# A change to a kernel

A Trainium2 kernel in raw Bass. Each change is traced through the code before it is run; then its result is given, and at the end why.

## The inputs

The reference program's inputs, by name, type and shape:

~~~text
L0_attn_x: float32 [4, 512, 256]
L0_attn_wq: float32 [256, 256]
L0_attn_wk: float32 [64, 256]
L0_attn_wv: float32 [64, 256]
L0_attn_wo: float32 [256, 256]
L0_ffn_SU_ug: float32 [256]
L0_ffn_SU_dp: float32 [1024]
L0_ffn_Wscale_ug: float32 [2048]
L0_ffn_Wscale_dp: float32 [256]
L0_ffn_W_up: float32 [1024, 256]
L0_ffn_W_gate: float32 [1024, 256]
L0_ffn_W_down: float32 [256, 1024]
L1_attn_weight_qkv: float32 [768, 256]
L1_attn_weight_out: float32 [256, 256]
L1_ffn_gate_weight: float32 [64, 256]
L1_ffn_e_score_correction_bias: float32 [64]
L1_ffn_gate_proj: float32 [64, 176, 256]
L1_ffn_up_proj: float32 [64, 176, 256]
L1_ffn_down_proj: float32 [64, 256, 176]
~~~

## The kernel

This version passes the check below. Parts that the changes do not touch are left out, as marked.

~~~python
import numpy as np
from contextlib import ExitStack
import concourse.bass as bass
from concourse import mybir
F32 = mybir.dt.float32
BF16 = mybir.dt.bfloat16
FP16 = mybir.dt.float16
U32 = mybir.dt.uint32
I32 = mybir.dt.int32
ALU = mybir.AluOpType
ACT = mybir.ActivationFunctionType
AX = mybir.AxisListType
P = 128
B, T, D = 4, 512, 256
TOK = B * T
NT = TOK // P
TPB = T // P
KD = D // P
EPS = 1e-5
H0, HKV, HD = 32, 8, 8
REP = H0 // HKV
QK = H0 * HD + HKV * HD
QKV = QK + HKV * HD
SCALE0 = HD ** -0.5
NP_ = 3
# ... lines 26 to 30 left out
NI0 = INTER0 // P
H1, DH1 = 16, 16
SCALE1 = DH1 ** -0.5
NE, TOPK, NG, TOPG = 64, 8, 8, 4
# ... lines 35 to 41 left out
NLOAD = NBLK + 4
# ... lines 43 to 50 left out
def sbuf(ctx, nc, name, shape, dt=F32):
    return ctx.enter_context(nc.sbuf_tensor(name, shape, dt))
def psum(ctx, nc, name, shape, dt=F32):
    return ctx.enter_context(nc.psum_tensor(name, shape, dt))
def sems(ctx, nc, *names):
    return [ctx.enter_context(nc.semaphore(n)) for n in names]
def prime(eng, *semaphores):
    for s in semaphores:
        eng.sem_inc(s, 1)
def apart(eng, sem):
    eng.sem_inc(sem, 1)
class Chain:
    def __init__(self, eng, sem):
        self.eng, self.sem, self.base, self.n = eng, sem, 0, 0
    def did(self, ins):
        ins.then_inc(self.sem, 1)
        self.n += 1
    def last(self):
        self.eng.wait_ge(self.sem, self.base + self.n)
    def step(self, ins):
        self.did(ins)
        self.last()
    def enter(self, i, per):
        self.start = self.n
        self.base = i * per
    def leave(self, count, per):
        assert self.n - self.start == per, (self.n - self.start, per)
        self.base, self.n = 0, self.start + count * per
def layer0(nc, t, x_sb, yn):
    ctx = ExitStack()
    with ctx:
# ... lines 82 to 91 stand in the diff
        causal = sbuf(ctx, nc, "a_causal", [P, P], BF16)
        mask = sbuf(ctx, nc, "a_mask", [P, T])
        w_qkv = sbuf(ctx, nc, "a_w_qkv", [P, KD, QKV])
# ... lines 95 to 103 stand in the diff
        mv = sbuf(ctx, nc, "a_mv", [P, NT, 2])
        var = sbuf(ctx, nc, "a_var", [P, NT])
        std = sbuf(ctx, nc, "a_std", [P, NT])
        rstd = sbuf(ctx, nc, "a_rstd", [P, NT])
        xnT = sbuf(ctx, nc, "a_xnT", [P, NX, KD, HALF])
        qk = sbuf(ctx, nc, "a_qk", [P, 2, QK])
# ... lines 110 to 117 stand in the diff
        qT = sbuf(ctx, nc, "a_qT", [RQ, NQ, HKV, T], BF16)
        kT = sbuf(ctx, nc, "a_kT", [RQ, 2, HKV, T], BF16)
        masked = sbuf(ctx, nc, "a_masked", [P, 2, T], BF16)
        headmax = sbuf(ctx, nc, "a_headmax", [P, 2, HKV, TPB])
        negmaxT = sbuf(ctx, nc, "a_negmaxT", [HKV * TPB, P])
        m_rest = sbuf(ctx, nc, "a_m_rest", [HKV * TPB, P])
        m_parts = sbuf(ctx, nc, "a_m_parts", [HKV * TPB, 2, NP_, P], BF16)
        probs = sbuf(ctx, nc, "a_probs", [P, HKV, 1280])
        y_raw = sbuf(ctx, nc, "a_y_raw", [P, T])
        rden = sbuf(ctx, nc, "a_rden", [P, TPB, 4])
        spare = probs[:, :, :].rearrange("p g c -> p (g c)")
        w_raw = spare[:, 0:4096].rearrange("p (k m i) -> p k m i", k=KD, m=2)
        wd_raw = spare[:, 4096:6144].rearrange("p (j d) -> p j d", d=D)
# ... lines 131 to 136 stand in the diff
        ps_t = psum(ctx, nc, "a_ps_t", [P, TPB, P])
        ps_f = psum(ctx, nc, "a_ps_f", [P, 512])
        ps_r = psum(ctx, nc, "a_ps_r", [P, 512])
        ps_parts = ps_r[:, :].bitcast(BF16).rearrange("p (m c) -> p m c", c=P)
        ps_h = (ps_f[:, :], ps_t[:, :, :].rearrange("p a c -> p (a c)"))
        (id_in, const_in, mask_in, ones_in, had_in, wgu_in, wd_in, wqkv_in, scale_in, dve_step, pool_step,
         had_ready, had_copied, down_had, down_copied, w_ready, v_clear, var_ready, std_ready, rstd_ready,
# ... lines 144 to 157 stand in the diff
        k_loaded = sems(ctx, nc, "a_k_loaded0", "a_k_loaded1")
        block = ctx.enter_context(nc.Block())
        UNITS = [[(0, 0)], [(3, 0), (1, P)], [(2, 0)]]
# ... lines 161 to 168 stand in the diff
        def parts_at(s):
            f = (s - 2) // 8 + EARLY - 1
            return f if s % 8 == 2 and f < NT else None
# ... lines 172 to 184 stand in the diff
            def store(f):
# ... lines 186 to 214 stand in the diff
                    sp.dma_start(qT[MROW + p:MROW + p + 1, n % NQ].rearrange("p g s -> p (g s)"),
# ... lines 216 to 222 stand in the diff
                if n:
                    load_maximum(n - 1)
                if n + TPB < NT:
# ... lines 226 to 238 stand in the diff
            q3 = qk[:, f % 2, :].rearrange("p (h c) -> p h c", c=HD)
            q4 = qk[:, f % 2, :].rearrange("p (h c r) -> p h c r", c=HD // 2, r=2)
            b4 = rot_b[:, :].rearrange("p (h c r) -> p h c r", c=HD // 2, r=2)
            cos = rope[:, f % TPB, 0:1, :].to_broadcast([P, QK // HD, HD])
            sin = rope[:, f % TPB, 1:2, :].rearrange("p a (c r) -> p a c r", r=2)
            ch.did(E.tensor_tensor(rot[:, :].rearrange("p (h c) -> p h c", c=HD), q3, cos, ALU.mult))
            for r in range(2):
                ch.did(E.tensor_tensor(b4[:, :, :, r], q4[:, :, :, 1 - r],
                                       sin[:, :, :, r].to_broadcast([P, QK // HD, HD // 2]), ALU.mult))
            ch.last()
# ... lines 249 to 297 stand in the diff
                    pool.wait_ge(m_in, (n - 1) * NP_ * 16)
                mp = m_parts[:, n % 2]
                nc.gpsimd.tensor_copy(mp[:, 0, :], negmaxT[:, :]).then_inc(m_split, 1)
                pool.wait_ge(m_split, n * NP_ + 1)
                nc.gpsimd.tensor_tensor(m_rest[:, :], negmaxT[:, :], mp[:, 0, :], ALU.subtract)\
                  .then_inc(m_rested, 1)
                pool.wait_ge(m_rested, n + 1)
                nc.gpsimd.tensor_copy(mp[:, 1, :], m_rest[:, :]).then_inc(m_split, 1)
                pool.wait_ge(m_split, n * NP_ + 2)
# ... lines 307 to 314 stand in the diff
                    split(n - 1)
                if f + 1 < NT:
                    normalize_x(nc.gpsimd, f + 1, xn_pool)
                if f < NT:
# ... lines 319 to 343 stand in the diff
                if n >= NX:
                    act.wait_ge(gu_ready, (n - NX + 1) * NI0)
                ps = ps_s[:, f % 2, 0:D] if f < EARLY else ps_r[:, 0:D]
                nc.scalar.activation(xnT[:, n % NX, :, f % 2 * P:(f % 2 + 1) * P],
                                     ps.rearrange("p (k c) -> p k c", k=KD), ACT.Copy).then_inc(xT_copied, 1)
            def copy_qkv(f):
                act.wait_ge(qkv_ready, f + 1)
                if f >= 2:
                    act.wait_ge(*rotated(f - 2))
                if f // TPB >= NV:
                    act.wait_ge(pv_done, (f // TPB - NV + 1) * 8)
                ps = ps_e[:, f % 2, :] if f < EARLY else ps_r[:, :]
                nc.scalar.activation(qk[:, f % 2, :], ps[:, 0:QK], ACT.Copy).then_inc(qkv_copied, 1)
                nc.scalar.activation(v_pad[:, f % (NV * TPB), :, 0:HD],
                                     ps[:, QK:QKV].rearrange("p (g d) -> p g d", d=HD),
                                     ACT.Copy).then_inc(qkv_copied, 1)
            def copy_parts(f):
                act.wait_ge(partsT_ready, f + 1)
# ... lines 362 to 384 stand in the diff
                nc.scalar.activation(w_gu[:, m, w, h * 512:(h + 1) * 512], ps_h[c % 2], ACT.Copy,
# ... lines 386 to 391 stand in the diff
                act.wait_ge(gu_ready, n * NI0 + i + 1)
                if n * NI0 + i >= 2:
                    act.wait_ge(h_ready, n * NI0 + i - 1)
                nc.scalar.activation(th[:, i % 2, :], ps_f[:, 0:HALF], ACT.Tanh,
                                     scale=half_g[:, i:i + 1]).then_inc(th_ready, 1)
            act.wait_ge(half_ready, 1)
            for s in range(END):
# ... lines 399 to 402 left out
                if y is not None:
                    act.wait_ge(pv_done, y + 1)
                    if y:
                        act.wait_ge(yT_ready, y)
                    nc.scalar.activation(y_raw[:, :], ps_y[:, :], ACT.Copy).then_inc(y_copied, 1)
                i = s - LAG
                if 0 <= i < HEADS:
# ... lines 410 to 416 stand in the diff
                        nc.scalar.activation(probs[:, i % HKV, UCOL[u]:UCOL[u + 1]],
                                             ps_e[:, (i * 3 + u) % 2, 0:w],
                                             ACT.Exp, scale=SCALE0).then_inc(exp_done, 1)
                f = front_at(s, 1)
# ... lines 421 to 429 left out
        def _(dve):
            V = nc.vector
            ch = Chain(dve, dve_step)
            def statistics(b0, b1):
                for f in range(b0 * TPB, b1 * TPB):
                    if f % TPB == 0:
                        dve.wait_ge(x_in[f // TPB], 16)
                    ch.did(V.bn_stats(stats[:, f, :], x_sb[:, f, :]))
                ch.last()
                for f in range(b0 * TPB, b1 * TPB):
                    ch.did(V.bn_aggr(mv[:, f, :], stats[:, f, :]))
                ch.last()
                s = slice(b0 * TPB, b1 * TPB)
                V.tensor_scalar(var[:, s], mv[:, s, 1], EPS, None, ALU.add).then_inc(var_ready, 1)
            def invert(b0, b1, n):
                s = slice(b0 * TPB, b1 * TPB)
# ... lines 446 to 468 stand in the diff
                if n >= 2:
                    dve.wait_ge(max_done, n - 1)
                for q, c in MUNITS[u]:
                    w = (q + 1) * P
# ... lines 473 to 476 left out
            def normalize(y):
                dve.wait_ge(yT_ready, y + 1)
                y4 = ps_t[:, :, :].rearrange("p a (j c) -> p a j c", c=VW)
                V.reciprocal(rden[:, :, :], y4[:, :, :, HD]).then_inc(den_ready, 1)
                dve.wait_ge(den_ready, y + 1)
# ... lines 482 to 484 left out
                V.tensor_tensor(o[:, :, G, :, h, :], y4[:, :, :, 0:HD],
                                rden[:, :, :].rearrange("p a (j c) -> p a j c", c=1)
                                .to_broadcast([P, TPB, 4, HD]), ALU.mult).then_inc(norm_done, 1)
            def gate(n, i):
                dve.wait_ge(th_ready, n * NI0 + i + 1)
                V.scalar_tensor_tensor(th[:, i % 2, :], th[:, i % 2, :], 1.0, ps_f[:, 0:HALF],
                                       ALU.add, ALU.mult).then_inc(g_ready, 1)
                if n and i == 0:
                    dve.wait_ge(down_ready, n * 2)
                dve.wait_ge(g_ready, n * NI0 + i + 1)
                V.scalar_tensor_tensor(hT[:, i, :], ps_f[:, HALF:2 * HALF], half_gu[:, i:i + 1],
                                       th[:, i % 2, :], ALU.mult, ALU.mult).then_inc(h_ready, 1)
            def add(n, i):
                f = n * 2 + i
                dve.wait_ge(down_ready, f + 1)
                V.tensor_tensor(x_sb[:, f, :], x_sb[:, f, :], ps_f[:, 0:D], ALU.add).then_inc(added, 1)
            for s in range(END):
# ... lines 502 to 504 left out
                if s % HKV == 1 and s > HKV and s // HKV <= STEPS:
                    n = s // HKV - 1
                    dve.wait_ge(mT_ready, n + 1)
                    if n:
                        dve.wait_ge(m_split, n * NP_)
# ... lines 510 to 514 left out
                if n is not None:
                    if c < NI0:
                        gate(n, c)
                    elif c % 2:
                        add(n, (c - NI0) // 2)
# ... lines 520 to 534 stand in the diff
                ps = ps_s[:, f % 2, :] if f < EARLY else ps_r[:, :]
                for k in range(KD):
                    ins = nc.tensor.transpose(ps[:, k * P:(k + 1) * P], yn[:, f, k * P:(k + 1) * P],
                                              ident[:, :])
                ins.then_inc(xT_ready, 1)
            def project(f):
# ... lines 541 to 545 left out
                    pe.wait_ge(staged, f)
                ps = ps_e[:, f % 2, :] if f < EARLY else ps_r[:, :]
                for k in range(KD):
                    ins = nc.tensor.matmul(ps[:, 0:QKV], xnT[:, f // 2 % NX, k, f % 2 * P:(f % 2 + 1) * P],
# ... lines 550 to 577 stand in the diff
            pe.wait_ge(wd_in, 16)
            wd = wd_raw.rearrange("p (c a) d -> p c (a d)", c=4)
            for c in range(4):
                if c >= 2:
                    pe.wait_ge(down_copied, c - 1)
                nc.tensor.matmul(ps_h[c % 2], had[:, 2, :], wd[:, c, :], start=True, stop=True)\
                  .then_inc(down_had, 1)
            pe.wait_ge(wgu_in, 32)
            pe.wait_ge(const_in, 48)
            for c in range(8):
                m, w, h = c // 4, c // 2 % 2, c % 2
                if c < 2:
                    pe.wait_ge(down_copied, 3 + c)
# ... lines 591 to 599 left out
            transpose_x(TPB)
            project(TPB)
            pe.wait_ge(ones_in, 32)
            def max_scores(i, u):
# ... lines 604 to 610 stand in the diff
                if x >= 2:
                    pe.wait_ge(max_done, x - 1)
                else:
                    pe.wait_ge(xT_copied, EARLY)
# ... lines 615 to 620 left out
            def key_scores(i, u):
                n, g = divmod(i, HKV)
                b = n // REP
                if g == 0 and u == 0:
                    pe.wait_ge(m_in, (n + 1) * NP_ * 16)
# ... lines 626 to 628 left out
                else:
                    pe.wait_ge(qkv_copied, EARLY * 2)
# ... lines 631 to 636 left out
                ins.then_inc(st_ready, 1)
            def values(y, u):
                n, G = divmod(y, 2)
                b = n // REP
                if u == 0:
                    if y:
                        pe.wait_ge(y_copied, y)
# ... lines 644 to 653 left out
            def transpose_y(y):
                pe.wait_ge(y_copied, y + 1)
                if y:
                    pe.wait_ge(norm_done, y)
# ... lines 658 to 661 left out
                ins.then_inc(yT_ready, 1)
            def transpose_max(n):
                pe.wait_ge(max_done, (n + 1) * HKV * 3)
# ... lines 665 to 667 left out
                if y > 0:
                    pe.wait_ge(norm_done, min(y, 2 * STEPS))
                if n:
                    pe.wait_ge(neg_ready, n)
                nc.tensor.transpose(ps_t[0:HKV * TPB, 0, :],
                                    headmax[:, n % 2].rearrange("p g a -> p (g a)"),
                                    ident[:, :]).then_inc(mT_ready, 1)
            def gate_up(n, i):
                if n * NI0 + i:
                    pe.wait_ge(h_ready, n * NI0 + i)
# ... lines 678 to 688 left out
            def down(n, i, part):
                f = n * 2 + i
                if part == 0:
                    pe.wait_ge(h_ready, (n + 1) * NI0)
# ... lines 693 to 699 stand in the diff
                if part:
                    ins.then_inc(down_ready, 1)
            for s in range(END):
# ... lines 703 to 737 left out
def layer1_front(nc, t, x_sb, yn, xT, logits):
    ctx = ExitStack()
    with ctx:
        ident = sbuf(ctx, nc, "c_ident", [P, P])
# ... lines 742 to 747 left out
        var = sbuf(ctx, nc, "c_var", [P, NT])
        std = sbuf(ctx, nc, "c_std", [P, NT])
# ... lines 750 to 754 left out
        (w_in, step, yT_ready, yT_copied, o_ready, x_added, var_ready, std_ready, rstd_ready, xn_ready,
         xn_stored, xT_ready, xT_copied, r_ready, r_copied) = sems(
# ... lines 757 to 761 left out
        def _(sp):
            sp.dma_start(ident[:, :], t["ident"]).then_inc(w_in, 16)
# ... lines 764 to 770 left out
        def _(pool):
            for n in range(NT):
                pool.wait_ge(rstd_ready, n // TPB + 1)
                nc.gpsimd.tensor_scalar(xn[:, n, :], x_sb[:, n, :], mv[:, n, 0:1], rstd[:, n:n + 1],
                                        ALU.subtract, ALU.mult).then_inc(xn_ready, 1)
        @block.scalar
        def _(act):
            def copy_yT(n):
                act.wait_ge(yT_ready, n + 1)
                if n >= 2:
                    act.wait_ge(o_ready, n - 1)
                nc.scalar.activation(yT[:, n % 2, :], ps_yT[:, n % 2, 0:D], ACT.Copy).then_inc(yT_copied, 1)
            def root(b):
                act.wait_ge(var_ready, b + 1)
                nc.scalar.activation(std[:, b * TPB:(b + 1) * TPB], var[:, b * TPB:(b + 1) * TPB],
                                     ACT.Sqrt).then_inc(std_ready, 1)
            def copy_xT(n):
                act.wait_ge(xT_ready, n + 1)
                nc.scalar.activation(xT[:, n, :], ps_xT[:, n % 2, 0:D], ACT.Copy).then_inc(xT_copied, 1)
            def copy_r(n):
                act.wait_ge(r_ready, n + 1)
                nc.scalar.activation(logits[:, n, :], ps_r[:, n % 2, 0:NE], ACT.Copy).then_inc(r_copied, 1)
# ... lines 793 to 806 left out
        def _(dve):
            ch = Chain(dve, step)
            V = nc.vector
            for b in range(B):
# ... lines 811 to 825 left out
                V.tensor_scalar(var[:, s], mv[:, s, 1], EPS, None, ALU.add).then_inc(var_ready, 1)
                dve.wait_ge(std_ready, b + 1)
                V.reciprocal(rstd[:, s], std[:, s]).then_inc(rstd_ready, 1)
        @block.tensor
        def _(pe):
            pe.wait_ge(w_in, 48)
            def transpose_y(n):
# ... lines 833 to 837 left out
                ins.then_inc(yT_ready, 1)
# ... lines 839 to 875 left out
def layer1_routing(nc, t, logits, xT, qkv1, block_expert, expert_f, inv, dst, last):
    ctx = ExitStack()
    with ctx:
        NOH, POOL = 10, 5
        w_qkv = sbuf(ctx, nc, "d_w_qkv", [P, KD, 3 * D])
# ... lines 881 to 895 left out
        row = sbuf(ctx, nc, "d_row", [P, NLOAD])
# ... lines 897 to 940 left out
        def _(sp):
# ... lines 942 to 956 left out
            sp.dma_start(t["blocks"].rearrange("(c p) -> p c", p=P), be_i[:, :],
                         allow_slow_non_contiguous=True).then_inc(be_out, 16)
            sp.dma_start(t["blocks_f"].rearrange("(c p) -> p c", p=P), be[:, :],
                         allow_slow_non_contiguous=True).then_inc(be_out, 16)
# ... lines 961 to 968 left out
        def _(pool):
# ... lines 970 to 975 left out
        def _(act):
# ... lines 977 to 982 left out
        def _(dve):
# ... lines 984 to 1049 left out
            src = 0
            for k in range(6):
# ... lines 1052 to 1054 left out
                src = 1 + k % 2
# ... lines 1056 to 1095 left out
        def _(pe):
# ... lines 1097 to 1112 left out
            for a in range(2):
# ... lines 1114 to 1116 left out
                last = (a + 1) * half - 1
# ... lines 1118 to 1131 left out
            rest = {24: (14, 0), 48: (14, 1), 72: (15, 0), 96: (15, 1)}
# ... lines 1133 to 1141 left out
def layer1_experts(nc, t, x_sb, qkv1, block_expert, expert_f, inv, dst, last):
    ctx = ExitStack()
    with ctx:
        NS, NW, NY, NQ = 8, 8, 4, 4
        LEAD, NF = 2, 6
        PAIRS = B * (B + 1) // 2
        ident = sbuf(ctx, nc, "e_ident", [P, P])
# ... lines 1149 to 1179 left out
        x_in = sems(ctx, nc, *(f"e_x_in{i}" for i in range(NS)))
# ... lines 1181 to 1184 left out
        (dve_step, summed, x_done_a, x_done_b, stored) = sems(
            ctx, nc, "e_dve_step", "e_summed", "e_x_done_a", "e_x_done_b", "e_stored")
# ... lines 1187 to 1201 left out
        def part(j):
            n, x = divmod(j, BPN)
            if x < 4 * B:
                return n, x // 4, x % 4
            x -= 4 * B + 1
            if x < 0:
                return n, B - 1, 5
            return (n, x // 7, 6 + x % 7) if x < 7 * B else (n, 0, None)
        @block.sync
        def _(sp):
# ... lines 1212 to 1240 left out
        def _(pool):
# ... lines 1242 to 1261 left out
        def _(act):
# ... lines 1263 to 1268 left out
            def copy_y(j):
# ... lines 1270 to 1273 left out
                nc.scalar.activation(y[:, j % NY, :], ps_y[:, 0:D], ACT.Copy,
                                     scale=weight[:, j % NQ:j % NQ + 1]).then_inc(y_copied, 1)
            for j in range(NBLK + 2):
# ... lines 1277 to 1283 left out
                if k == 5:
                    act.wait_ge(s_ready, n * B + B)
                    nc.scalar.activation(e1[:, :, :], s1[:, :, :], ACT.Exp,
                                         scale=SCALE1).then_inc(e_ready, 1)
# ... lines 1288 to 1294 left out
        def _(dve):
# ... lines 1296 to 1300 left out
            def weigh(j):
# ... lines 1302 to 1305 left out
                V.scalar_tensor_tensor(pick[:, :], iota[:, :], expert_f[:, j:j + 1],
                                       x[:, j % NS, D:ROW], ALU.is_equal, ALU.mult,
                                       accum_out=weight[:, j % NQ:j % NQ + 1]).then_inc(weighed, 1)
            def gate(j):
# ... lines 1310 to 1312 left out
                V.tensor_tensor(h[:, j % 2, :], sg[:, j % 2, :], ps_gu[:, j % 2, INTER1:2 * INTER1],
                                ALU.mult).then_inc(h_ready, 1)
# ... lines 1315 to 1319 left out
            def attention(n, l, k):
# ... lines 1321 to 1333 left out
                if k == 3:
                    ch.step(V.tensor_reduce(mx[:, :], s.rearrange("p m h -> p h m"),
                                            AX.X, ALU.max))
                    V.tensor_tensor(s, s,
                                    mx[:, :].rearrange("p (a h) -> p a h", a=1).to_broadcast([P, m, H1]),
                                    ALU.subtract).then_inc(s_ready, 1)
# ... lines 1340 to 1353 left out
                if k == 8:
                    V.tensor_reduce(y1[:, :], prod[:, 0:m, :].rearrange("p m d -> p d m"),
                                    AX.X, ALU.add).then_inc(y1_ready, 1)
# ... lines 1357 to 1381 left out
        def _(pe):
            pe.wait_ge(const_in, 48)
            def transpose_x(j):
                pe.wait_ge(x_in[j % NS], (j // NS + 1) * 16)
# ... lines 1386 to 1393 left out
            def gate_up(j, expert):
                pe.wait_ge(xT_copied, j + 1)
                pe.wait_ge(w_ready, expert + 1)
# ... lines 1397 to 1410 left out
            def down(j, expert):
                pe.wait_ge(hT_copied, j + 1)
                if j:
                    pe.wait_ge(y_copied, j)
# ... lines 1415 to 1422 left out
            for j in range(NBLK + 2):
# ... lines 1424 to 1435 left out
                if k == 9:
                    pe.wait_ge(y1_ready, n * B + l + 1)
# ... lines 1438 to 1440 left out
                    ins.then_inc(yT_ready, 1)
                if k == 10:
                    pe.wait_ge(yT_copied, n * B + l + 1)
# ... lines 1444 to 1457 left out
def kernel_program(nc, t):
    ctx = ExitStack()
    with ctx:
        x_sb = sbuf(ctx, nc, "x_sb", [P, NT, D])
# ... lines 1462 to 1465 left out
        dst = sbuf(ctx, nc, "dst", [P, NLOAD], U32)
        block_expert = sbuf(ctx, nc, "block_expert", [1, 2 * P], I32)
        expert_f = sbuf(ctx, nc, "expert_f", [P, 2 * P])
        last = sbuf(ctx, nc, "last", [1, NE], I32)
# ... lines 1470 to 1474 left out
def constants():
# ... lines 1476 to 1481 left out
    causal = np.where(np.arange(P)[None, :] > np.arange(P)[:, None], -3e38, 0.0)
    c["mask"] = np.concatenate([np.zeros((P, T - P)), causal], axis=1).astype(np.float32)
    c["causal"] = causal.T.astype(np.dtype("bfloat16"))
    before = np.arange(P)[:, None] < np.arange(P)[None, :]
# ... lines 1486 to 1504 left out
def kernel(**inputs):
    import numpy as _np
    import concourse.bacc as _bacc
    from concourse import mybir as _mybir
    from concourse.bass_utils import run_bass_kernel_spmd as _run
# ... lines 1510 to 1524 stand in the diff
    given["e_down"] = a["L1_ffn_down_proj"].reshape(NE, D, 2, HI1).transpose(0, 3, 2, 1)
    nc = _bacc.Bacc("TRN2", target_bir_lowering=False, num_devices=1)
    arrays, t = {}, {}
    for name, v in given.items():
        arrays[name] = _np.ascontiguousarray(v)
# ... lines 1530 to 1537 left out
~~~

## The check

Each version is built for the chip and then run in the instruction-level simulator with its race detector on. The run must end, and the outputs must be finite and agree with the reference within bounds. A version can fail by a data race, a semaphore race, a deadlock, NaN or inf, wrong values, a read of memory that it has not written, or a refusal by the build. The simulator fills memory that was never written with NaN and refuses most reads of bytes that still belong to an earlier tile.

## Change 1, to the kernel above

~~~diff
--- before.py
+++ after.py
@@ -82,10 +82,11 @@
         HEADS = B * H0 // REP * REP
         STEPS = HEADS // HKV
         LAG, END = 12, HEADS + 12 + 5
-        EARLY = TPB + 1
+        EARLY, OWN = TPB + 1, TPB
+        FFN0 = 4
         HALF = T // 2
         NQ, NV, NX = 3, 3, 3
-        STEPS_R = 10
+        STEPS_R, NS_ = 7, NP_ * 2 + 2
         RQ = MROW + NP_
         ident = sbuf(ctx, nc, "a_ident", [P, P])
         identb = sbuf(ctx, nc, "a_identb", [P, P], BF16)
@@ -95,9 +96,8 @@
         rope = sbuf(ctx, nc, "a_rope", [P, TPB, 2, HD])
         w_gu = sbuf(ctx, nc, "a_w_gu", [P, KD, 2, INTER0])
         w_down = sbuf(ctx, nc, "a_w_down", [P, NI0, D])
-        su_ug = sbuf(ctx, nc, "a_su_ug", [P, KD])
-        su_dp = sbuf(ctx, nc, "a_su_dp", [P, NI0])
-        ws_ug = sbuf(ctx, nc, "a_ws_ug", [P, 2, NI0])
+        scales = sbuf(ctx, nc, "a_scales", [P, KD + 3 * NI0])
+        warm = sbuf(ctx, nc, "a_warm", [P, 1])
         half_g = sbuf(ctx, nc, "a_half_g", [P, NI0])
         half_gu = sbuf(ctx, nc, "a_half_gu", [P, NI0])
         stats = sbuf(ctx, nc, "a_stats", [P, NT, 6])
@@ -110,8 +110,8 @@
         rot = sbuf(ctx, nc, "a_rot", [P, QK])
         rot_b = sbuf(ctx, nc, "a_rot_b", [P, QK])
         rest = sbuf(ctx, nc, "a_rest", [P, QK])
-        parts = sbuf(ctx, nc, "a_parts", [P, 2, NP_ * QK], BF16)
-        stage = sbuf(ctx, nc, "a_stage", [P, 2, NP_ * 2 + 2, P], BF16)
+        parts = sbuf(ctx, nc, "a_parts", [P, 2, NS_ * P], BF16)
+        stage = sbuf(ctx, nc, "a_stage", [P, 2, NS_, P], BF16)
         v_pad = sbuf(ctx, nc, "a_v_pad", [P, NV * TPB, HKV, VW])
         th = sbuf(ctx, nc, "a_th", [P, 2, HALF])
         hT = sbuf(ctx, nc, "a_hT", [P, NI0, HALF])
@@ -131,6 +131,8 @@
         wd_a = spare[:, 6144:8192].rearrange("p (j d) -> p j d", d=D)
         had = spare[:, 8192:8576].rearrange("p (a c) -> p a c", c=P)
         ws_dp = spare[:, 8576:8832]
+        su_ug, su_dp = scales[:, 0:KD], scales[:, KD:KD + NI0]
+        ws_ug = scales[:, KD + NI0:KD + 3 * NI0].rearrange("p (m i) -> p m i", m=2)
         ps_s = psum(ctx, nc, "a_ps_s", [P, 2, 512])
         ps_e = psum(ctx, nc, "a_ps_e", [P, 2, 512])
         ps_y = psum(ctx, nc, "a_ps_y", [P, 512])
@@ -144,14 +146,14 @@
          xn_dve, xn_pool, xT_ready, xT_copied, qkv_ready, qkv_copied, parts_dve, parts_pool,
          partsT_ready, staged, gu_ready, th_ready, g_ready, h_ready, down_ready, added,
          max_ready, max_done, mT_ready, neg_ready, m_rested, m_split, m_in, st_ready, exp_done, pv_done,
-         y_copied, yT_ready, den_ready, norm_done, rot_dve, rot_pool, half_ready) = sems(
+         y_copied, yT_ready, den_ready, norm_done, rot_dve, rot_pool, half_ready, warm_set, pad_set) = sems(
             ctx, nc, *("a_" + s for s in (
                 "id_in const_in mask_in ones_in had_in wgu_in wd_in wqkv_in scale_in dve_step pool_step "
                 "had_ready had_copied down_had down_copied w_ready v_clear var_ready std_ready rstd_ready "
                 "xn_dve xn_pool xT_ready xT_copied qkv_ready qkv_copied parts_dve parts_pool "
                 "partsT_ready staged gu_ready th_ready g_ready h_ready down_ready added "
                 "max_ready max_done mT_ready neg_ready m_rested m_split m_in st_ready exp_done pv_done "
-                "y_copied yT_ready den_ready norm_done rot_dve rot_pool half_ready").split()))
+                "y_copied yT_ready den_ready norm_done rot_dve rot_pool half_ready warm_set pad_set").split()))
         x_in = sems(ctx, nc, *(f"a_x_in{b}" for b in range(B)))
         q_loaded = sems(ctx, nc, *(f"a_q_loaded{i}" for i in range(NQ)))
         stored = sems(ctx, nc, "a_stored0", "a_stored1")
@@ -161,8 +163,8 @@
         UCOL = [0, 512, 1024, 1280]
         MUNITS = [[(3, 0)], [(2, 0), (0, 3 * P)], [(1, 0)]]
         def ffn_at(s):
-            n, c = divmod(s, 16)
-            return (n, c) if 0 <= s < 16 * 2 * B and c < 12 else (None, None)
+            n, c = divmod(s - FFN0, 16)
+            return (n, c) if 0 <= n < 2 * B and c < 12 else (None, None)
         def front_at(s, c):
             f = s // 8 + EARLY
             return f if s >= 0 and s % 8 == c and f < NT else None
@@ -172,13 +174,31 @@
         def group_at(s, c):
             n = s - LAG - 4 - c
             return n // 4 if n >= 0 and n % 4 == 0 and n < HEADS else None
+        def part_rows(b, h0, h1):
+            return t["qk_parts"][b].rearrange("m p s -> (m p) s")[h0 * NP_ * HD:h1 * NP_ * HD]
+        def load_k(eng, b):
+            if b >= 2:
+                eng.wait_ge(st_ready, (b - 1) * 32 * 3)
+            for j in range(NP_):
+                for i in range(NP_):
+                    r = (j * NP_ + i) * HD
+                    eng.dma_start(kT[r:r + HD, b % 2],
+                                  part_rows(b, H0, H0 + HKV).rearrange("(h j d) s -> j d h s", j=NP_, d=HD)[j])\
+                       .then_inc(k_loaded[b % 2], 16)
         @block.sync
         def _(sp):
+            def load_x(b):
+                sp.dma_start(x_sb[:, TPB * b:TPB * (b + 1), :],
+                             t["x"][T * b:T * (b + 1), :].rearrange("(i p) d -> p i d", p=P))\
+                  .then_inc(x_in[b], 16)
+            load_x(1)
             sp.dma_start(had, t["had"]).then_inc(had_in, 16)
             sp.dma_start(wd_raw, t["w_downT"].rearrange("(j p) d -> p j d", p=P)).then_inc(wd_in, 16)
             for m, name in enumerate(("w_gateT", "w_upT")):
                 sp.dma_start(w_raw[:, :, m, :],
                              t[name].rearrange("(k p) i -> p k i", p=P)).then_inc(wgu_in, 16)
+            load_x(2)
+            load_x(3)
             sp.dma_start(mask[:, :], t["mask"]).then_inc(mask_in, 16)
             for r in range(2):
                 sp.dma_start(kT[MROW:RQ, r], t["ones"].to_broadcast([NP_, HKV, T])).then_inc(ones_in, 16)
@@ -186,29 +206,15 @@
                 sp.wait_ge(staged, f + 1)
                 sp.dma_start(t["qk_parts"][f // TPB, :, :, f % TPB * P:(f % TPB + 1) * P]
                              .rearrange("m p s -> p m s"), stage[:, f % 2]).then_inc(stored[f % 2], 16)
-            def load_k(b):
-                for r in range(2):
-                    sp.wait_ge(stored[r], (b + 1) * TPB // 2 * 16)
-                if b >= 2:
-                    sp.wait_ge(st_ready, (b - 1) * 32 * 3)
-                for i in range(NP_):
-                    for j in range(NP_):
-                        r = (i * NP_ + j) * HD
-                        slot, row = ((6, 0), (7, 0), (7, 64))[j]
-                        sp.dma_start(kT[r:r + HD, b % 2],
-                                     t["qk_parts"][b, slot, row:row + HKV * HD]
-                                     .rearrange("(h d) s -> d h s", d=HD)).then_inc(k_loaded[b % 2], 16)
             def load_q(n):
                 b, h = divmod(n, REP)
                 if n >= NQ:
                     sp.wait_ge(st_ready, (n - NQ + 1) * HKV * 3)
-                for i in range(NP_):
-                    for j in range(NP_):
-                        r = (i * NP_ + j) * HD
-                        sp.dma_start(qT[r:r + HD, n % NQ],
-                                     t["qk_parts"][b, 2 * i:2 * i + 2]
-                                     .rearrange("m (g h d) s -> h d (m g) s", d=HD, h=REP)[h])\
-                          .then_inc(q_loaded[n % NQ], 16)
+                for j in range(NP_):
+                    r = j * NP_ * HD
+                    sp.dma_start(qT[r:r + NP_ * HD, n % NQ],
+                                 part_rows(b, 0, H0).rearrange("(g h x) s -> h x g s", h=REP, x=NP_ * HD)[h])\
+                      .then_inc(q_loaded[n % NQ], 16)
             def load_maximum(n):
                 sp.wait_ge(m_split, (n + 1) * NP_)
                 for p in range(NP_):
@@ -216,7 +222,8 @@
                                  m_parts[:, n % 2, p, :]).then_inc(m_in, 16)
             for f in range(TPB):
                 store(f)
-            load_k(0)
+            for r in range(2):
+                sp.wait_ge(stored[r], TPB // 2 * 16)
             for n in range(NQ):
                 load_q(n)
             for n in range(STEPS + 1):
@@ -226,13 +233,15 @@
                     store(n + TPB)
                 m = n + 1
                 if m % TPB == 0 and m < STEPS:
-                    load_k(m // TPB)
+                    for r in range(2):
+                        sp.wait_ge(stored[r], (m + TPB) // 2 * 16)
+                    load_k(sp, m // TPB)
                 if NQ <= m < STEPS:
                     load_q(m)
         def rotated(f):
-            return (rot_dve, f * STEPS_R + 3) if f < EARLY else (rot_pool, (f - EARLY) * STEPS_R + 3)
+            return (rot_dve, f * STEPS_R + 3) if f < OWN else (rot_pool, (f - OWN) * STEPS_R + 3)
         def rotate(eng, E, f, did, done):
-            n = 0 if f < EARLY else EARLY
+            n = 0 if f < OWN else OWN
             ch = Chain(eng, did)
             ch.base = (f - n) * STEPS_R
             eng.wait_ge(qkv_copied, (f + 1) * 2)
@@ -249,49 +258,22 @@
             ch.step(E.tensor_tensor(rot[:, :], rot[:, :], rot_b[:, :], ALU.add))
             if f >= 2:
                 eng.wait_ge(partsT_ready, f - 1)
-            nq, nk = H0 * HD, HKV * HD
-            def part(p):
-                return ((parts[:, f % 2, p * nq:(p + 1) * nq], slice(0, nq)),
-                        (parts[:, f % 2, NP_ * nq + p * nk:NP_ * nq + (p + 1) * nk], slice(nq, QK)))
-            for o, c in part(0):
-                ch.did(E.tensor_copy(o, rot[:, c]))
-            ch.last()
-            for o, c in part(0):
-                ch.did(E.tensor_tensor(rest[:, c], rot[:, c], o, ALU.subtract))
-            ch.last()
-            for o, c in part(1):
-                ch.did(E.tensor_copy(o, rest[:, c]))
-            ch.last()
-            for (o, c), (o1, _) in zip(part(2), part(1)):
-                ins = E.tensor_tensor(o, rest[:, c], o1, ALU.subtract)
-                ins.then_inc(done, 1)
-            eng.wait_ge(done, (f - n + 1) * 2)
+            heads = parts[:, f % 2, 0:NP_ * QK].rearrange("p (h i d) -> p h i d", i=NP_, d=HD)
+            rot3, rest3 = (x[:, :].rearrange("p (h d) -> p h d", d=HD) for x in (rot, rest))
+            ch.step(E.tensor_copy(heads[:, :, 0, :], rot3))
+            ch.step(E.tensor_tensor(rest3, rot3, heads[:, :, 0, :], ALU.subtract))
+            ch.step(E.tensor_copy(heads[:, :, 1, :], rest3))
+            E.tensor_tensor(heads[:, :, 2, :], rest3, heads[:, :, 1, :], ALU.subtract).then_inc(done, 1)
+            eng.wait_ge(done, f - n + 1)
         def normalize_x(E, f, done):
             E.tensor_scalar(yn[:, f, :], x_sb[:, f, :], mv[:, f, 0:1], rstd[:, f:f + 1],
                             ALU.subtract, ALU.mult).then_inc(done, 1)
         @block.gpsimd
         def _(pool):
+            pool.memset(parts[:, :, NP_ * QK:], 0.0).then_inc(pad_set, 1)
             pool.memset(v_pad[:, :, :, :], 0.0).then_inc(v_clear, 1)
             pool.wait_ge(v_clear, 1)
             pool.memset(v_pad[:, :, :, HD:HD + 1], 1.0).then_inc(v_clear, 1)
-            PRE = 6 + NI0
-            ch = Chain(pool, pool_step)
-            pool.wait_ge(down_copied, 4)
-            src, dst = wd_a, wd_raw
-            for h in (1, 2, 4):
-                a = src.rearrange("p (u r h) d -> p u r (h d)", r=2, h=h)
-                o = dst.rearrange("p (u r h) d -> p u r (h d)", r=2, h=h)
-                ch.did(nc.gpsimd.tensor_tensor(o[:, :, 0, :], a[:, :, 0, :], a[:, :, 1, :], ALU.add))
-                ch.step(nc.gpsimd.tensor_tensor(o[:, :, 1, :], a[:, :, 0, :], a[:, :, 1, :], ALU.subtract))
-                src, dst = dst, src
-            pool.wait_ge(scale_in, 64)
-            for j in range(NI0):
-                ch.did(nc.gpsimd.tensor_scalar(dst[:, j, :], src[:, j, :], su_dp[:, j:j + 1], None,
-                                               ALU.mult))
-            ch.last()
-            assert ch.n == PRE
-            scale = ws_dp.rearrange("p (a d) -> p a d", a=1).to_broadcast([P, NI0, D])
-            nc.gpsimd.tensor_tensor(w_down[:, :, :], dst, scale, ALU.mult).then_inc(w_ready, 1)
             def split(n):
                 pool.wait_ge(neg_ready, n + 1)
                 if n >= 2:
@@ -307,8 +289,11 @@
                 nc.gpsimd.tensor_tensor(mp[:, 2, :], m_rest[:, :], mp[:, 1, :], ALU.subtract)\
                   .then_inc(m_split, 1)
             pool.wait_ge(rstd_ready, 2)
+            normalize_x(nc.gpsimd, TPB, xn_pool)
             normalize_x(nc.gpsimd, EARLY, xn_pool)
-            pool.wait_ge(parts_dve, EARLY * 2)
+            pool.wait_ge(parts_dve, OWN)
+            rotate(pool, nc.gpsimd, TPB, rot_pool, parts_pool)
+            pool.wait_ge(rstd_ready, 3)
             for n in range(STEPS + 1):
                 f = n + EARLY
                 if n:
@@ -319,25 +304,16 @@
                     rotate(pool, nc.gpsimd, f, rot_pool, parts_pool)
         @block.scalar
         def _(act):
-            for b in range(B):
-                act.dma_start(x_sb[:, TPB * b:TPB * (b + 1), :],
-                              t["x"][T * b:T * (b + 1), :].rearrange("(i p) d -> p i d", p=P))\
-                   .then_inc(x_in[b], 16)
-                if b == 0:
-                    act.dma_start(ident[:, :], t["ident"]).then_inc(id_in, 16)
-                    for c0, c1, name in ((0, H0 * HD, "wqT"), (H0 * HD, QK, "wkT"), (QK, QKV, "wvT")):
-                        act.dma_start(w_qkv[:, :, c0:c1],
-                                      t[name].rearrange("(k p) i -> p k i", p=P)).then_inc(wqkv_in, 16)
-                    act.dma_start(rope[:, :, :, :], t["rope"]).then_inc(const_in, 16)
-                    act.dma_start(identb[:, :], t["identb"]).then_inc(const_in, 16)
-                    act.dma_start(causal[:, :], t["causal"]).then_inc(const_in, 16)
-                    act.dma_start(su_ug[:, :], t["su_ug"].rearrange("(k p) -> p k", p=P),
-                                  allow_slow_non_contiguous=True).then_inc(scale_in, 16)
-                    act.dma_start(su_dp[:, :], t["su_dp"].rearrange("(k p) -> p k", p=P),
-                                  allow_slow_non_contiguous=True).then_inc(scale_in, 16)
-                    act.dma_start(ws_ug[:, :, :], t["ws_ug"].rearrange("(m i p) -> p m i", p=P, m=2),
-                                  allow_slow_non_contiguous=True).then_inc(scale_in, 16)
-                    act.dma_start(ws_dp, t["ws_dp"].partition_broadcast(P)).then_inc(scale_in, 16)
+            act.dma_start(x_sb[:, 0:TPB, :], t["x"][0:T, :].rearrange("(i p) d -> p i d", p=P)).then_inc(x_in[0], 16)
+            act.dma_start(ident[:, :], t["ident"]).then_inc(id_in, 16)
+            act.dma_start(w_qkv[:, :, :], t["w_qkv0T"].rearrange("(k p) i -> p k i", p=P)).then_inc(wqkv_in, 16)
+            act.dma_start(rope[:, :, :, :], t["rope"]).then_inc(const_in, 16)
+            act.dma_start(identb[:, :], t["identb"]).then_inc(const_in, 16)
+            act.dma_start(causal[:, :], t["causal"]).then_inc(const_in, 16)
+            act.dma_start(scales[:, :], t["scales"]).then_inc(scale_in, 16)
+            act.dma_start(ws_dp, t["ws_dp"]).then_inc(scale_in, 16)
+            act.wait_ge(warm_set, 1)
+            nc.scalar.activation(warm[:, :], warm[:, :], ACT.Sqrt).then_inc(warm_set, 1)
             def copy_xT(f):
                 act.wait_ge(xT_ready, f + 1)
                 n = f // 2
@@ -362,23 +338,27 @@
                 if f >= 2:
                     act.wait_ge(stored[f % 2], f // 2 * 16)
                 nc.scalar.activation(stage[:, f % 2], ps_parts, ACT.Copy).then_inc(staged, 1)
-            act.wait_ge(var_ready, 1)
-            nc.scalar.activation(std[:, 0:TPB], var[:, 0:TPB], ACT.Sqrt).then_inc(std_ready, 1)
+            def root(b0, b1, n):
+                act.wait_ge(var_ready, n)
+                nc.scalar.activation(std[:, b0 * TPB:b1 * TPB], var[:, b0 * TPB:b1 * TPB], ACT.Sqrt)\
+                   .then_inc(std_ready, 1)
+            def copy_down(c):
+                act.wait_ge(down_had, c + 1)
+                nc.scalar.activation(wd_a[:, 2 * c:2 * c + 2, :],
+                                     ps_h[c % 2].rearrange("p (j d) -> p j d", d=D),
+                                     ACT.Copy).then_inc(down_copied, 1)
+            root(0, 1, 1)
             for f in range(TPB):
                 copy_xT(f)
             act.wait_ge(v_clear, 2)
             for f in range(2):
                 copy_qkv(f)
-            act.wait_ge(var_ready, 2)
-            nc.scalar.activation(std[:, TPB:NT], var[:, TPB:NT], ACT.Sqrt).then_inc(std_ready, 1)
-            for f in range(2, TPB):
-                copy_qkv(f)
+            root(1, 2, 2)
+            copy_qkv(2)
             for c in range(4):
-                act.wait_ge(down_had, c + 1)
-                nc.scalar.activation(wd_a[:, 2 * c:2 * c + 2, :],
-                                     ps_h[c % 2].rearrange("p (j d) -> p j d", d=D),
-                                     ACT.Copy).then_inc(down_copied, 1)
-            act.wait_ge(scale_in, 64)
+                copy_down(c)
+            copy_qkv(3)
+            act.wait_ge(scale_in, 32)
             for c in range(8):
                 m, w, h = c // 4, c // 2 % 2, c % 2
                 act.wait_ge(had_ready, c + 1)
@@ -386,6 +366,10 @@
                                      scale=su_ug[:, m:m + 1]).then_inc(had_copied, 1)
                 if c % 2:
                     copy_parts(c // 2)
+            for r in range(2):
+                act.wait_ge(stored[r], TPB // 2 * 16)
+            load_k(act, 0)
+            root(2, B, 3)
             copy_xT(TPB)
             copy_qkv(TPB)
             def tanh(n, i):
@@ -410,7 +394,7 @@
                     if i >= 8:
                         act.wait_ge(pv_done, i // 4 - 1)
                     elif i == 0:
-                        act.wait_ge(w_ready, 1)
+                        act.wait_ge(w_ready, 2)
                     for u in range(3):
                         act.wait_ge(st_ready, i * 3 + u + 1)
                         w = UCOL[u + 1] - UCOL[u]
@@ -446,23 +430,44 @@
                 dve.wait_ge(std_ready, n)
                 V.reciprocal(rstd[:, s], std[:, s]).then_inc(rstd_ready, 1)
                 dve.wait_ge(rstd_ready, n)
+            V.memset(warm[:, :], 1.0).then_inc(warm_set, 1)
             statistics(0, 1)
             invert(0, 1, 1)
             for f in range(TPB):
                 normalize_x(V, f, xn_dve)
-            statistics(1, B)
+            statistics(1, 2)
             dve.wait_ge(const_in, 48)
             rotate(dve, V, 0, rot_dve, parts_dve)
-            invert(1, B, 2)
-            normalize_x(V, TPB, xn_dve)
-            for f in range(1, EARLY):
+            invert(1, 2, 2)
+            for f in range(1, OWN):
                 rotate(dve, V, f, rot_dve, parts_dve)
-            dve.wait_ge(scale_in, 64)
+            statistics(2, B)
+            invert(2, B, 3)
+            dve.wait_ge(scale_in, 32)
             V.tensor_scalar(half_g[:, :], ws_ug[:, 1, :], 0.5, None, ALU.mult).then_inc(half_ready, 1)
             dve.wait_ge(half_ready, 1)
             V.tensor_tensor(half_gu[:, :], half_g[:, :], ws_ug[:, 0, :], ALU.mult).then_inc(half_ready, 1)
             dve.wait_ge(half_ready, 2)
             dve.wait_ge(mask_in, 16)
+            def down_piece(n):
+                if n == 0:
+                    dve.wait_ge(down_copied, 4)
+                if n < 6:
+                    h, src, dst = 1 << n // 2, (wd_a, wd_raw, wd_a)[n // 2], (wd_raw, wd_a, wd_raw)[n // 2]
+                    a = src.rearrange("p (u r h) d -> p u r (h d)", r=2, h=h)
+                    o = dst.rearrange("p (u r h) d -> p u r (h d)", r=2, h=h)
+                    ch.step(V.tensor_tensor(o[:, :, n % 2, :], a[:, :, 0, :], a[:, :, 1, :],
+                                            ALU.subtract if n % 2 else ALU.add))
+                elif n < 8:
+                    s = slice((n - 6) * 4, (n - 5) * 4)
+                    ch.step(V.tensor_tensor(wd_raw[:, s, :], wd_raw[:, s, :],
+                                            su_dp[:, s].rearrange("p (j a) -> p j a", a=1)
+                                            .to_broadcast([P, 4, D]), ALU.mult))
+                else:
+                    s = slice((n - 8) * 4, (n - 7) * 4)
+                    V.tensor_tensor(w_down[:, s, :], wd_raw[:, s, :],
+                                    ws_dp.rearrange("p (a d) -> p a d", a=1).to_broadcast([P, 4, D]),
+                                    ALU.mult).then_inc(w_ready, 1)
             def max_unit(i, u):
                 n = i * 3 + u
                 dve.wait_ge(max_ready, n + 1)
@@ -520,15 +525,19 @@
                 if s < HEADS:
                     max_unit(s, 1)
                     max_unit(s, 2)
+                if s < 10:
+                    down_piece(s)
         @block.tensor
         def _(pe):
             def transpose_x(f):
+                if f < OWN:
+                    pe.wait_ge(xn_dve, f + 1)
+                else:
+                    pe.wait_ge(xn_pool, f - OWN + 1)
                 if f < EARLY:
-                    pe.wait_ge(xn_dve, f + 1)
                     if f >= 2:
                         pe.wait_ge(xT_copied, f - 1)
                 else:
-                    pe.wait_ge(xn_pool, f - EARLY + 1)
                     if f >= 6:
                         pe.wait_ge(qkv_copied, f * 2)
                     pe.wait_ge(staged, min(f - 1, TPB))
@@ -550,28 +559,22 @@
                                            w_qkv[:, k, :], start=(k == 0), stop=(k == KD - 1))
                 ins.then_inc(qkv_ready, 1)
             def parts_T(f):
-                if f < EARLY:
-                    pe.wait_ge(parts_dve, (f + 1) * 2)
+                if f < OWN:
+                    pe.wait_ge(parts_dve, f + 1)
                 else:
-                    pe.wait_ge(parts_pool, (f - EARLY + 1) * 2)
+                    pe.wait_ge(parts_pool, f - OWN + 1)
                 if f >= TPB:
                     pe.wait_ge(xT_copied, min(f + 2, NT))
                 if f:
                     pe.wait_ge(staged, f)
-                for p in range(NP_):
-                    for m in range(2):
-                        nc.tensor.transpose(ps_parts[:, p * 2 + m, :],
-                                            parts[:, f % 2, (p * 2 + m) * P:(p * 2 + m + 1) * P],
-                                            identb[:, :])
-                for p in range(2):
-                    ins = nc.tensor.transpose(ps_parts[:, NP_ * 2 + p, :],
-                                              parts[:, f % 2, NP_ * H0 * HD + p * HKV * HD:
-                                                    NP_ * H0 * HD + (p + 2) * HKV * HD], identb[:, :])
+                for m in range(NS_):
+                    ins = nc.tensor.transpose(ps_parts[:, m, :], parts[:, f % 2, m * P:(m + 1) * P], identb[:, :])
                 ins.then_inc(partsT_ready, 1)
             pe.wait_ge(id_in, 16)
+            pe.wait_ge(pad_set, 1)
             for f in range(TPB):
                 transpose_x(f)
-            pe.wait_ge(wqkv_in, 48)
+            pe.wait_ge(wqkv_in, 16)
             for f in range(TPB):
                 project(f)
             pe.wait_ge(had_in, 16)
@@ -604,7 +607,7 @@
                 n, g = divmod(i, HKV)
                 b = n // REP
                 if g == 0 and u == 0:
-                    pe.wait_ge(q_loaded[n % NQ], (n // NQ + 1) * 9 * 16)
+                    pe.wait_ge(q_loaded[n % NQ], (n // NQ + 1) * NP_ * 16)
                     if n % REP == 0:
                         pe.wait_ge(k_loaded[b % 2], (b // 2 + 1) * 9 * 16)
                 x = i * 3 + u
@@ -693,7 +696,7 @@
                     if i:
                         pe.wait_ge(added, f)
                     if f == 0:
-                        pe.wait_ge(w_ready, 1)
+                        pe.wait_ge(w_ready, 2)
                 for k in range(part * 4, part * 4 + 4):
                     ins = nc.tensor.matmul(ps_f[:, 0:D], hT[:, k, i * P:(i + 1) * P], w_down[:, k, :],
                                            start=(k == 0), stop=(k == NI0 - 1))
@@ -1510,15 +1513,15 @@
     a = {k: _np.asarray(v) for k, v in inputs.items()}
     given = constants()
     given["x"] = a["L0_attn_x"].reshape(TOK, D)
-    for name, key in (("wqT", "L0_attn_wq"), ("wkT", "L0_attn_wk"), ("wvT", "L0_attn_wv"),
-                      ("woT", "L0_attn_wo"), ("w_upT", "L0_ffn_W_up"), ("w_gateT", "L0_ffn_W_gate"),
+    given["w_qkv0T"] = _np.concatenate([a[key].T for key in ("L0_attn_wq", "L0_attn_wk", "L0_attn_wv")], axis=1)
+    for name, key in (("woT", "L0_attn_wo"), ("w_upT", "L0_ffn_W_up"), ("w_gateT", "L0_ffn_W_gate"),
                       ("w_downT", "L0_ffn_W_down"), ("w_qkv1T", "L1_attn_weight_qkv"),
                       ("wo1T", "L1_attn_weight_out"), ("routerT", "L1_ffn_gate_weight")):
         given[name] = a[key].T
-    for name, key in (("su_ug", "L0_ffn_SU_ug"), ("su_dp", "L0_ffn_SU_dp"),
-                      ("ws_ug", "L0_ffn_Wscale_ug"), ("ws_dp", "L0_ffn_Wscale_dp"),
-                      ("router_bias", "L1_ffn_e_score_correction_bias")):
-        given[name] = a[key]
+    given["router_bias"] = a["L1_ffn_e_score_correction_bias"]
+    given["scales"] = _np.concatenate([a[key].reshape(-1, P).T for key in
+                                       ("L0_ffn_SU_ug", "L0_ffn_SU_dp", "L0_ffn_Wscale_ug")], axis=1)
+    given["ws_dp"] = _np.broadcast_to(a["L0_ffn_Wscale_dp"], (P, D))
     given["e_gu"] = _np.concatenate(
         [a[key].reshape(NE, INTER1, KD, P).transpose(0, 3, 2, 1)
          for key in ("L1_ffn_gate_proj", "L1_ffn_up_proj")], axis=-1)
~~~

### Trace

1. Hunks in order.
 - Constants: `OWN` = 4, `EARLY` = 5, `FFN0 = 4`, `STEPS_R` 7, `NS_` 8.
 - Buffers: `scales` replaces three tiles, `warm` is new, `parts` is padded to `NS_ * P`, and `su_*`/`ws_ug` become views.
 - Semaphores: `warm_set`, `pad_set`.
 - `ffn_at` is shifted by `FFN0`.
 - Sync: `load_x`, `part_rows`, `load_k` taking an engine, and `load_q` with 3 DMAs.
 - `rotate`: head-major parts, one `done` per tile.
 - Pool: down-weight work removed, tile 4 normalised and rotated there.
 - Scalar: merged loads, warm Sqrt, `root` in three parts, `copy_down` order, `load_k(act, 0)`, `w_ready` 2.
 - Vector: statistics in three parts, `down_piece`.
 - PE: `transpose_x`, `parts_T`, waits.
 - Host: concatenated inputs.

2. `rotate` count. Three `did` calls, the add, then copy, subtract, copy give 3+1+3 = 7 = `STEPS_R`. The last subtract goes to `done`, awaited at `f - n + 1`. `rotated(f)` at `f*7+3` means the three reads of `qk` ended. The first Pool rotation is f=4 with base 0, and `rotated(4)` is `(rot_pool, 3)`. The counts agree.

3. Parts layout. A column is head*24 + part*8 + d, so 40 heads fill 960 columns and the pad is 64 (960..1023). Who writes the pad? `pool.memset(parts[:, :, NP_ * QK:], 0.0)` increments `pad_set`, and PE has `pe.wait_ge(pad_set, 1)` before any transpose. Eight transposes of 128 bf16 columns fill the 2 KiB of `ps_r`. Each is of even unit-step width, which the Trainium skill's PSUM page allows for 2-byte transposes.

4. q and k loads. `load_q` writes rows j*24..j*24+23 with x = i*8+d, so row block (j,i) holds q part i. `load_k` writes block (j,i) with k part j. All nine products appear once. Head order g*4+h is kept by `"(g h x) s -> h x g s"`. PE waits for 3*16 per q use and 9*16 per k use, matching the DMAs. For b=0, ACT waits for both `stored[r]` at 32, which are two full stores each, before reading DRAM. At m=4 SP waits for `(4+4)//2*16` = 64, four stores per slot. For b=2, `st_ready` 96 protects `kT[0]`. Closed.

5. Does the prologue deadlock? ACT `root(1, 2, 2)` needs `var_ready` 2; DVE runs `statistics(1, 2)` before `rotate(0)`, so it arrives. `copy_qkv(3)` needs `rot_dve` 10, from `rotate(1)`, which needs only `qkv_copied` 4 and `std_ready` 2. `copy_down` needs projections 0..3, whose `ps_e` slots were freed by copies 0 and 1. `copy_parts(3)` needs `parts_dve` 4, issued before `invert(2, B, 3)`. ACT then performs `root(2, B, 3)`. No cycle among printed lines.

6. Pool tile 4. `rstd_ready` 2 covers tiles 4..7, so normalising 4 and 5 is valid. Shared `rot`, `rot_b`, `rest` are handed over by `pool.wait_ge(parts_dve, OWN)`. `rstd_ready` 3 precedes tiles 8 and above. `transpose_x(4)` waits `xn_pool` 1, which is tile 4. Closed.

7. `down_piece`. n = 0..5 ping-pongs `wd_a` and `wd_raw`, ending in `wd_raw`; 6 and 7 scale it in place; 8 and 9 write `w_down` and raise `w_ready` to 2. Each earlier piece ends with `ch.step`. PE's reads of `wd_raw` precede `down_copied` 4. ACT overwrites `probs` only after `w_ready` 2 at s=12, and DVE finishes at s=9. Scales come through `scale_in` 32 from two DMAs. Closed.

8. The warm activation reads `warm` after the DVE memset (`warm_set` 1). Three `root` calls match three inversions. Host `scales` is columns k, then j, then m*8+i, agreeing with the views.

9. `FFN0`. With the old function, step c of FFN block n stood at s = 16n + c; now it stands at s = 16n + 4 + c. At s=0..3 `divmod` gives n = -1, hence `(None, None)`. Block 7 ends at s = 112+4+11 = 127, below `END` = 145. PE's first `down` moves to c=8, s=12, after `w_ready`. That direction is safe.

10. What else is paced against the FFN? `xnT` has `NX` = 3 slots, and `copy_xT` contains `if n >= NX: act.wait_ge(gu_ready, (n - NX + 1) * NI0)`. For f=6, n=3, so the wait is `gu_ready` >= 8: all of `gate_up(0, 0..7)`. When does ACT meet it? `front_at(s, c)` gives f = s//8 + 5 at s%8 == c, so f=6 belongs to s = 8 + c. ACT's printed `f = front_at(s, 1)` places a front action for f=6 at s=9. Its body is left out. Copying x comes before copying qkv of one tile, so if that action is either copy, `copy_xT(6)` falls at s=9 or earlier.

11. Could `gu_ready` reach 8 while ACT stands at s=9? `gate_up(0, 7)` has `pe.wait_ge(h_ready, n * NI0 + i)`, so `h_ready` 7. That needs DVE `gate(0, 6)`, whose `dve.wait_ge(th_ready, n * NI0 + i + 1)` needs `th_ready` 7. Only ACT's `tanh(0, 6)` supplies it, at c=6, now s=10 when ACT takes `ffn_at(s)`. ACT's stream is in order, so `tanh(0, 6)` lies behind the blocked `copy_xT(6)`. The cycle is: ACT waits for PE `gate_up(0, 7)`, PE for DVE `gate(0, 6)`, DVE for ACT `tanh(0, 6)`.

12. Was the old spacing free of this? Formerly c=7 stood at s=7, two steps before s=9, so `tanh(0, 6)` was already issued. The slack was about two steps and the shift is four. The same pattern recurs at f=8: s=25 waits `gu_ready` 16, while `gate_up(1, 7)` stands at s=27. The calls to `tanh` and `gate_up` are in omitted loop lines; only a call looking ahead, such as `ffn_at(s + 1)`, would move `tanh(0, 6)` before the wait. The old guard `0 <= s` suggests lag rather than lead, and a lag deepens the cycle.

13. Other places show no fault: SBUF growth is small, bank use on PE is in unchanged order, and the new DVE operands are SBUF only.

14. Weighing: the only fault found is the slot wait on `xnT` against the delayed FFN. It is a program-order cycle, independent of timing, first met at s=9. The remaining doubt is the omitted dispatch lines. The forecast is a hang.

Verdict before the run: it deadlocks (chance of passing: 14 in 100).

### Result

The version deadlocked.

~~~text
DeadlockException: Deadlock detected!
simulate(): machine quiescent with 12 timeline(s) still parked — deadlock:
  Core 0: PE waits for ACT, ACT waits for PE.
  Core 0: PE is stuck at I-4152 (EventSemaphore, just before kernel.py:571): a_xT_copied (Sem123) is 6 and must be >= 7. ACT I-729 (Activation, kernel.py:323) would add 1, but ACT is stuck at it; 9 more instructions would add to it.
  Core 0: ACT is stuck at I-729 (Activation, kernel.py:323): a_gu_ready (Sem130) is 6 and must be >= 8. PE I-4166 (Matmult, kernel.py:688) would add 1, but comes 13 instructions after I-4152, where PE is stuck; 57 more instructions would add to it.
  Core 0: PL is stuck at I-310 (TensorTensor, kernel.py:253): a_qkv_copied (Sem125) is 12 and must be >= 14. ACT I-741 (Activation, kernel.py:332) would add 1, but comes 8 instructions after I-729, where ACT is stuck; 19 more instructions would
~~~

## Trying a fix

Steps 10 and 11 found it: ACT needs `a_gu_ready` 8 and has 6. PE, however, is parked at `a_xT_copied` 7, likely in `parts_T(5)` at s=10. A repair must put `gate_up(0, 7)` at s=9, needing `FFN0` at most 2.

~~~diff
--- before.py
+++ after.py
@@ -84,5 +84,5 @@
         LAG, END = 12, HEADS + 12 + 5
         EARLY, OWN = TPB + 1, TPB
-        FFN0 = 4
+        FFN0 = 2
         HALF = T // 2
         NQ, NV, NX = 3, 3, 3
~~~

With `FFN0` 2, `gate_up(0, 7)` stands at s=9, before `parts_T(5)` at s=10. The same margin returns every 16 steps. The first `down` is at s=10, after the last `down_piece` at s=9. No buffer or count grows. The risk is the order inside s=9, which rests on left-out dispatch lines, and a second fault the hang hid; the margin is thin but likely enough. Chance of passing: 77 in 100.

The patched version passed the check.

The run confirms the cure: the cycle is gone (simulator only, not run on a chip). It does not prove the order inside s=9, which the forecast took from left-out dispatch lines. "A repair must put `gate_up(0, 7)` at s=9, needing `FFN0` at most 2" is too strict: an earlier step also keeps it before s=10, and `NX` is another place to mend. Given up are two of the change's four steps of FFN delay. With `NX` at 4, `copy_xT(6)` has n = 3 and skips the `gu_ready` wait, so `FFN0` could stay 4 if SBUF has room for a fourth `xnT` slot; this was not tried.

## Why change 1 failed

The deciding rule comes from code and message: an instruction behind a wait in its own stream cannot help to satisfy that wait, directly or through another engine. PE waits before `parts_T(5)` for `xT_copied` 7, which `copy_xT(6)` on ACT would give. ACT waits there for `gu_ready` 8, which takes `gate_up(0, 6)` and `gate_up(0, 7)`, and both lie behind PE's wait. In the passing kernel both waits stood too, but c = 7 stood at s = 7, before `parts_T(5)` at s = 10. These steps come from the printed `ffn_at` and `parts_at`; the calls on PE are left out. A chip would hang too (not run): the Trainium skill's hang guide lists unsatisfiable semaphore waits as a cause, and its TensorE page keeps matmuls in program order.

The trace in hindsight. The forecast was right, but through another leg of the cycle than the reported one. Step 10 decided it, with the `gu_ready` 8 wait before `copy_xT(6)`.

Step 11, "PE for DVE `gate(0, 6)`", is not the reported wait: PE stands before `parts_T(5)`. Its `tanh(0, 6)` cycle rested on left-out dispatch lines and is not shown by the message.

Step 9, "That direction is safe", holds for `down` against `w_ready`, of which it speaks, but not for the whole shift: `gate_up(0, 6)` moves from s = 6 to s = 10. Step 13, "Other places show no fault", is false: it passes over the `xT_copied` wait in `parts_T`, where PE stops. Its "bank use on PE is in unchanged order" holds at most within one bank: across banks, `gate_up(0, 6)` on `ps_f` now follows `parts_T(5)` on `ps_r`.

To carry over. When a constant delays one pipeline inside a shared step loop, list each wait elsewhere that counts its progress, and check on every engine that the awaited instruction still precedes any wait depending on it.
